# A change to a kernel

A Trainium2 kernel in raw Bass. Each change is traced through the code before it is run; then its result is given, and at the end why.

## The inputs

From the reference program:

~~~python
kernel_name = 'mk_conv_seq_d2_conv_nchw512_r2_78c13a'
~~~

The reference program's inputs, by name, type and shape:

~~~text
x: float32 [2, 256, 32, 32]
L0_conv_bn1_g: float32 [256]
L0_conv_bn1_b: float32 [256]
L0_conv_bn2_g: float32 [256]
L0_conv_bn2_b: float32 [256]
L0_conv_qw: float32 [8, 32, 32]
L0_conv_kw: float32 [8, 32, 32]
L0_conv_vw: float32 [8, 32, 32]
L0_conv_out_w: float32 [256, 256]
L0_conv_out_b: float32 [256]
L0_conv_off_dw_w: float32 [32, 1, 6, 6]
L0_conv_off_dw_b: float32 [32]
L0_conv_off_pw_w: float32 [2, 32]
L0_conv_cpb_w1: float32 [2, 64]
L0_conv_cpb_b1: float32 [64]
L0_conv_cpb_w2: float32 [64, 64]
L0_conv_cpb_b2: float32 [64]
L0_conv_cpb_w3: float32 [64, 1]
L0_conv_cpb_b3: float32 [1]
L0_conv_mlp_w1: float32 [1024, 256]
L0_conv_mlp_b1: float32 [1024]
L0_conv_mlp_w2: float32 [256, 1024]
L0_conv_mlp_b2: float32 [256]
L1_conv_W_qkv: float32 [256, 768]
L1_conv_b_qkv: float32 [768]
L1_conv_W_out: float32 [256, 256]
L1_conv_b_out: float32 [256]
~~~

## The kernel

This version passes the check below. Parts that the changes do not touch are left out, as marked.

~~~python
import concourse.bass as bass
from concourse import mybir
from contextlib import ExitStack
import numpy as np
P = 128
B, C, H, W = 2, 256, 32, 32
N = H * W
CT = C // P
T = B * CT
NH, D = 8, 32
G = B * NH
HP = P // D
KD = 8
J = KD * KD
FT = 4 * C // P
TAPS, STRIDE = 6, 4
PADW, PADR = W + 2, 36
CH = 64
HALF = N // 2
NK = N // P
BN_INV = 1.0 / float(np.sqrt(np.float32(1.0 + 1e-5)))
SCALE = D ** -0.5
CHUNKS, PAIRS = 8, 32
PIECE = 16
AHEADQ, AHEAD1 = 2, 6
HRING, H2RING, BURST, ZRING = 4, 8, 4, 3
PARTS_S = [0, 0, 1, 1, 0, 2]
PARTS_W = [0, 1, 0, 1, 2, 0]
NR = len(PARTS_S)
KROWS = 32 + 16 + NR + 3
Q_STACK, K_STACK = [0, 0, 1], [0, 1, 0]
ROWS = D * len(Q_STACK)
HEADS3, PRING, AHEAD_MAX = 3, 6, 13
QUARTER = N // 4
WS_POOL = 4
SLOTS = G * NK
VEC = {}
# ... lines 38 to 43 left out
NVEC = _at
def build(nc, d, out):
    fp32, bf16, fp16, fp32r = mybir.dt.float32, mybir.dt.bfloat16, mybir.dt.float16, mybir.dt.float32r
    i32 = mybir.dt.int32
    ALU, ACT, AX = mybir.AluOpType, mybir.ActivationFunctionType, mybir.AxisListType
    ctx = ExitStack()
    with ctx:
        def sb(name, shape, dt=fp32):
            return ctx.enter_context(nc.sbuf_tensor(name, shape, dt))
        def sem(name):
            return ctx.enter_context(nc.semaphore(name))
        def dram(name, shape, dt):
            return nc.dram_tensor(name, shape, dt, kind="Internal").ap()
# ... lines 57 to 66 left out
        X = sb("X", [P, T, N])
        XN = sb("XN", [P, T, N])
# ... lines 69 to 76 left out
        wout = late[:, CT * 3 * C:CT * 4 * C].rearrange("p (t n) -> p t n", t=CT)
        bv = sb("bv", [P, NH, D])
        sc = sb("sc", [P, 4])
        pwl = sb("pwl", [P, T, 2, G])
# ... lines 81 to 93 left out
        S = sb("S", [P, G, CHUNKS, W], bf16)
        raw = sb("raw", [P, 2, J // 2 * W])
        U = [late[:, 3 * N + HALF * i:3 * N + HALF * (i + 1)] for i in range(2)]
        V2 = [late[:, 4 * N:4 * N + HALF], sb("V21", [P, HALF])]
        BT = sb("BT", [P, G, HALF])
# ... lines 99 to 121 left out
        ps = ctx.enter_context(nc.psum_tensor("ps", [P, 8 * 512], fp32))
        def bank(i, n=1):
            return ps[:, 512 * i:512 * (i + n)]
        z2 = [bank(2 * i, 2) for i in range(ZRING)]
        V1 = bank(6)
        zb = bank(7)
        def v(name, i=0, n=1):
            a = VEC[name][0] + i
            return vec[:, a:a + n]
        ld_vec, ld_bd, ld_w1, ld_late, ld_w2 = (sem(x) for x in ("ld_vec", "ld_bd", "ld_w1", "ld_late", "ld_w2"))
        ld_x = [sem(f"ld_x{b}") for b in range(B)]
        cleared = sem("cleared")
        dve_chain = sem("dve_chain")
        scales_ready, xn_ready, q_ready, q_saved = (sem(x) for x in ("scales_ready", "xn_ready", "q_ready", "q_saved"))
        xT_ready, xT_saved, conv_ready, gelu_ready = (sem(x) for x in ("xT_ready", "xT_saved", "conv_ready", "gelu_ready"))
        pwl_ready, pw_ready, off_ready, gxy_ready = (sem(x) for x in ("pwl_ready", "pw_ready", "off_ready", "gxy_ready"))
        grid_out, grid_in, w1p_ready, wl1_ready, wl1_saved = (sem(x) for x in ("grid_out", "grid_in", "w1p_ready", "wl1_ready", "wl1_saved"))
        pn_ready, ln_ready, sparts_ready, s_in = (sem(x) for x in ("pn_ready", "ln_ready", "sparts_ready", "s_in"))
        s_out = [sem(f"s_out{a}") for a in range(3)]
        ws_ready, kv_ready, kv_saved, k_ready, v_ready, k_saved, v_saved = (
            sem(x) for x in ("ws_ready", "kv_ready", "kv_saved", "k_ready", "v_ready", "k_saved", "v_saved"))
        abs_ready, hat_ready, ws_pool = sem("abs_ready"), sem("hat_ready"), sem("ws_pool")
        q_copied, qk_ready = sem("q_copied"), sem("qk_ready")
        raw_in, u_ready, v_ready1, z1_added, h1_ready, z2_ready, h2_ready, l3_done = (
            sem(x) for x in ("raw_in", "u_ready", "v_ready1", "z1_added", "h1_ready", "z2_ready", "h2_ready", "l3_done"))
        sf_ready, sf_out, fold_ready, fold_saved, neg_ready = (
            sem(x) for x in ("sf_ready", "sf_out", "fold_ready", "fold_saved", "neg_ready"))
        bias_saved, w3_ready = sem("bias_saved"), sem("w3_ready")
        max_found, max_moved, sum_found, sum_inverted = (sem(x) for x in ("max_found", "max_moved", "sum_found", "sum_inverted"))
        shifted, exped, normed, aT_ready, aT_saved, o_ready, o_saved = (
            sem(x) for x in ("shifted", "exped", "normed", "aT_ready", "aT_saved", "o_ready", "o_saved"))
        y_ready, x1_ready, xn2_ready, hid_ready, hid_saved, m_ready, x2_ready = (
            sem(x) for x in ("y_ready", "x1_ready", "xn2_ready", "hid_ready", "hid_saved", "m_ready", "x2_ready"))
        p_ready, f_hi, f_lo = (sem(x) for x in ("p_ready", "f_hi", "f_lo"))
        parts_out = [sem("parts_out0"), sem("parts_out1")]
        rec_done, qw_scaled, kv_cleared = sem("rec_done"), sem("qw_scaled"), sem("kv_cleared")
        vv_ready, vv_saved = sem("vv_ready"), sem("vv_saved")
        st_in = [sem(f"st_in{i}") for i in range(HEADS3)]
        added, sums_done = sem("added"), sem("sums_done")
        m_hi, m_lo, m_out, m_in, rT_in, ones_ready = sem("m_hi"), sem("m_lo"), sem("m_out"), sem("m_in"), sem("rT_in"), sem("ones_ready")
        sc_ready, mx_ready, st_ready, pr_ready, pv_done, o_done = (
            sem(x) for x in ("sc_ready", "mx_ready", "st_ready", "pr_ready", "pv_done", "o_done"))
        fin_ready, fin_saved, stored = (sem(x) for x in ("fin_ready", "fin_saved", "stored"))
        V = big[:, 0:4, :].rearrange("p a b -> p (a b)").rearrange("p (n j d) -> p n j d", j=NK, n=G)
        rT = XN
        qk3 = sb("qk3", [P, 2, N], fp32r)
        part = [[XN[:, 2 * i + a, :].bitcast(fp32r) for a in range(2)] for i in range(2)]
        QS = [h1h[:, 2 * i:2 * i + 2, :].rearrange("p a b -> p (a b)") for i in range(2)] + [qk3[:, 0, :]]
        KS = [h1l[:, 2 * i:2 * i + 2, :].rearrange("p a b -> p (a b)") for i in range(2)] + [qk3[:, 1, :]]
        PT = [big[:, 4 + i, :] for i in range(PRING)]
        PSUMS = [big[:, 11, :], BT[:, 14:16, :].rearrange("p a b -> p (a b)")]
        OT = [big[:, 10, QUARTER * i:QUARTER * (i + 1)] for i in range(2)]
        orec = [big[:, 10, QUARTER * i:QUARTER * (i + 1)] for i in (2, 3)]
        amax = [sb(f"amax{i}", [P, NK]) for i in range(HEADS3)]
        mparts = [sb(f"mparts{i}", [P, 2, NK], fp32r) for i in range(HEADS3)]
        ones = sb("ones", [P, D])
        out_v = out.rearrange("b (c p) n -> p b c n", p=P)
        x_v = d["x"].rearrange("b (c p) n -> p b c n", p=P)
        block = ctx.enter_context(nc.Block())
        @block.sync
        def _(sp):
            sp.dma_start(vec[:, :], d["vecs"]).then_inc(ld_vec, 16)
            for b in range(B):
                sp.dma_start(X[:, CT * b:CT * (b + 1), :], x_v[:, b]).then_inc(ld_x[b], 16)
            sp.dma_start(ident[:, :], d["ident"]).then_inc(ld_vec, 16)
            sp.dma_start(gridj[:, :], d["gridj"]).then_inc(ld_vec, 16)
            sp.dma_start(gridq[:, :], d["gridq"]).then_inc(ld_vec, 16)
            for h in range(2):
                sp.dma_start(w2[CH * h:CH * (h + 1), :], d["cw2"]).then_inc(ld_w2, 16)
            sp.dma_start(perm[:, :], d["perm"]).then_inc(ld_w2, 16)
            sp.wait_ge(cleared, 3)
            for w, src in ((qw, "qwT"), (kw, "kwT"), (vw, "vwT")):
                for h in range(HP):
                    sp.dma_start(w[D * h:D * (h + 1), :, D * h:D * (h + 1)],
                                 d[src].rearrange("(t h) c o -> h c t o", h=HP)[h]).then_inc(ld_bd, 16)
            sp.wait_ge(gxy_ready, 1)
            sp.dma_start(grid_d, gxy[:, :]).then_inc(grid_out, 16)
            sp.wait_ge(grid_out, 16)
            sp.dma_start(gb[:, :, :].rearrange("p a b -> p (a b)"),
                         grid_d.rearrange("a b -> (a b)").partition_broadcast(P)).then_inc(grid_in, 16)
            sv = s_d.rearrange("a g (m n) -> a m g n", m=8)
            sf = s_f.rearrange("(c g) n -> g c n", c=2)
            def load_raw(g):
                for x in range(2):
                    sp.dma_start(raw[CH * x:CH * (x + 1), :, :], sf[g][:, N * x:N * (x + 1)].partition_broadcast(CH)).then_inc(raw_in, 16)
            def send(a):
                sp.wait_ge(sparts_ready, a + 1)
                sp.dma_start(s_d[a], spt[a][G:2 * G, :]).then_inc(s_out[a], 16)
            def place(r):
                sp.dma_start(S[r:r + 113:16, :, :, :].rearrange("p g a b -> p g (a b)"), sv[PARTS_S[r]]).then_inc(s_in, 16)
# ... lines 212 to 235 left out
                sp.wait_ge(u_ready, 4 * g)
                sp.wait_ge(v_ready1, 2 * g)
                load_raw(g)
            def send_parts(n):
                which, t = n % 2, n // 2
                dst = (q_d, k_d)[which]
                for a, ready in enumerate((f_hi, f_lo)):
                    sp.wait_ge(ready, n + 1)
                    sp.dma_start(dst[a, P * t:P * (t + 1), :], part[which][a].bitcast(fp32)).then_inc(parts_out[which], 16)
            def load_head(n):
                i = n % HEADS3
                for r in range(len(Q_STACK)):
                    sp.dma_start(QS[i][D * r:D * (r + 1), :].bitcast(fp32), q_d[Q_STACK[r], D * n:D * (n + 1), :]).then_inc(st_in[i], 16)
                    sp.dma_start(KS[i][D * r:D * (r + 1), :].bitcast(fp32), k_d[K_STACK[r], D * n:D * (n + 1), :]).then_inc(st_in[i], 16)
            def move_max(n):
                sp.wait_ge(m_lo, n + 1)
                sp.dma_start(m_d[n].rearrange("a (q t) -> q a t", t=NK), mparts[n % HEADS3][:, :, :].bitcast(fp32)).then_inc(m_out, 16)
                sp.wait_ge(m_out, 16 * (n + 1))
                sp.dma_start(QS[n % HEADS3][ROWS:ROWS + 2, :].bitcast(fp32), m_d[n]).then_inc(m_in, 16)
            def place_head(n):
                sp.wait_ge(o_done, n + 1)
                row, t = D * (n % HP), n // HP
                for c in range(4):
                    sp.dma_start(rT[row:row + D, t, QUARTER * c:QUARTER * (c + 1)], OT[n % 2][D * c:D * (c + 1), :]).then_inc(rT_in, 16)
            for n in range(4):
                send_parts(n)
            for i in range(2):
                sp.wait_ge(parts_out[i], 32 * 2)
            for n in range(HEADS3):
                load_head(n)
            for n in range(4, 2 * T):
                send_parts(n)
            for i in range(2):
                sp.wait_ge(parts_out[i], 32 * T)
            move_max(0)
            for n in range(1, G):
                if n + 2 < G:
                    if n >= 2 or n + 2 >= HEADS3:
                        sp.wait_ge(st_ready, NK * (n + 2 - HEADS3 + 1))
                    load_head(n + 2)
                move_max(n)
                place_head(n - 1)
            place_head(G - 1)
            for n in range(T):
                for hf in range(2):
                    sp.wait_ge(fin_saved, 2 * n + hf + 1)
                    sp.dma_start(out_v[:, n // CT, n % CT, HALF * hf:HALF * (hf + 1)],
                                 X[:, n, HALF * hf:HALF * (hf + 1)]).then_inc(stored, 16)
            sp.wait_ge(stored, 16 * 2 * T)
        @block.gpsimd
        def _(pool):
            for m in (qw[:, :, :], kw[:, :, :], vw[:, :, :], qpad[:, :, :], pwl[:, :, :, :]):
                pool.memset(m, 0.0).then_inc(cleared, 1)
            for m in (ks[:, :, :, :], vs[:, :, :, :]):
                pool.memset(m, 0.0).then_inc(kv_cleared, 1)
            pool.wait_ge(ld_vec, 64)
            for i in range(2):
                pool.tensor_copy(S[:, 8 * i:8 * (i + 1), :, :].rearrange("p g a b -> p (g a) b"),
                                 v("one_rows").unsqueeze(2).to_broadcast((P, 8 * CHUNKS, W))).then_inc(cleared, 1)
            pool.wait_ge(q_saved, 2 * T)
            pool.wait_ge(xT_ready, 2 * T)
            for t in range(T):
                row = PADR * t + 1
                pool.tensor_copy(XN[:, t, :].rearrange("p (a b) -> p a b", b=W), qpad[:, row:row + H, 1:1 + W]).then_inc(q_copied, 1)
            for k in range(WS_POOL):
                pool.wait_ge(hat_ready, k + 2)
                pool.tensor_tensor(wsm[:, k, :], wsm[:, k, :], hx[:, :], ALU.mult).then_inc(ws_pool, 1)
            pool.wait_ge(kv_ready, 1)
            for m in range(1, PAIRS * G, 2):
                c, w, hf = m % PAIRS // 4, m % 4 // 2, m % 2
                if m % PIECE == 1:
                    pool.wait_ge(u_ready, 2 * (m // PIECE + 1))
                if m >= HRING:
                    pool.wait_ge(z2_ready, m - HRING + 1)
                if m >= 2:
                    pool.wait_ge(h1_ready, m - 1)
                shape, i = (P, 2, HALF // W, W), m // PIECE % 2
                r5 = "p (w y c q) -> p w y c q"
                u, a = (x[:, :].rearrange(r5, w=2, y=2, c=4)[:, w, :, c % 4, :] for x in (U[i], V2[i]))
                pool.tensor_tensor(h1[m % HRING].rearrange("p (y a b) -> p y a b", y=2, b=W), u.unsqueeze(2).to_broadcast(shape),
                                   a[:, :, HALF // W * hf:HALF // W * (hf + 1)].unsqueeze(3).to_broadcast(shape),
                                   ALU.add).then_inc(z1_added, 1)
            for u in range(G):
                pr = prob[u % 4].rearrange("p (i j) -> p i j", j=J)
                pool.wait_ge(sum_inverted, u + 1)
                pool.tensor_tensor(pr, pr, srec[u % 2][:, :].unsqueeze(2).to_broadcast((P, NK, J)), ALU.mult).then_inc(normed, 1)
            pool.wait_ge(ld_late, 16 * 6)
            pool.tensor_scalar(wqkv[:, :, 0:C], wqkv[:, :, 0:C], SCALE, None, ALU.mult).then_inc(qw_scaled, 1)
            pool.tensor_scalar(v("bq", 0, CT), v("bq", 0, CT), SCALE, None, ALU.mult).then_inc(qw_scaled, 1)
            pool.memset(ones[:, :], 1.0).then_inc(ones_ready, 1)
            pool.wait_ge(ones_ready, 1)
            for i in range(HEADS3):
                pool.tensor_copy(KS[i][ROWS:ROWS + 2, :], ones[ROWS:ROWS + 2, 0:1].to_broadcast((2, N))).then_inc(ones_ready, 1)
            pool.wait_ge(ones_ready, 1 + HEADS3)
            def max_parts(n):
                pool.wait_ge(mx_ready, NK * (n + 1))
                if n >= HEADS3:
                    pool.wait_ge(m_out, 16 * (n - HEADS3 + 1))
                hi, lo = (mparts[n % HEADS3][:, a, :] for a in range(2))
                pool.tensor_copy(hi, amax[n % HEADS3][:, :]).then_inc(m_hi, 1)
                pool.wait_ge(m_hi, n + 1)
                pool.tensor_tensor(lo, amax[n % HEADS3][:, :], hi.bitcast(fp32), ALU.subtract).then_inc(m_lo, 1)
            max_parts(0)
            for j in range(SLOTS // 2):
                if j % 4 == 1 and j // 4 + 1 < G:
                    max_parts(j // 4 + 1)
                pool.wait_ge(pr_ready, 2 * j + 2)
                if j >= 2:
                    pool.wait_ge(sums_done, j - 1)
                pool.tensor_tensor(PSUMS[j % 2], PT[2 * j % PRING], PT[(2 * j + 1) % PRING], ALU.add).then_inc(added, 1)
        @block.scalar
        def _(act):
# ... lines 348 to 365 left out
            for i in range(NK + 1):
                dst, src, pixel = (hx[:, :], gb[:, 0, :], v("px")) if i == 0 else (wsm[:, i - 1, :], gb[:, 1, :], v("py", i - 1))
                act.activation(dst, src, ACT.Abs, scale=-1.0, bias=pixel).then_inc(abs_ready, 1)
                act.wait_ge(abs_ready, i + 1)
                act.activation(dst, dst, ACT.Relu, scale=-1.0, bias=1.0).then_inc(hat_ready, 1)
            def piece(p, d):
                half = HALF // 4 * (p % 2)
                return raw[:, d, :].rearrange("p (k n) -> p k n", k=4)[:, :, half:half + HALF // 4]
            def first_sums(p):
                act.wait_ge(raw_in, 32 * (p // 2 + 1))
                if p >= 2:
                    act.wait_ge(h1_ready, PIECE * (p - 1))
                act.activation(U[p % 2][:, :].rearrange("p (k n) -> p k n", k=4), piece(p, 0), ACT.Identity,
                               scale=v("cw1x")).then_inc(u_ready, 1)
                act.activation(V2[p % 2][:, :].rearrange("p (k n) -> p k n", k=4), piece(p, 1), ACT.Identity,
                               scale=v("cw1y"), bias=v("cb1")).then_inc(u_ready, 1)
            def first_bounds(p):
                if p > 0:
                    act.wait_ge(h1_ready, PIECE * p - 1)
                act.activation(V1.rearrange("p (k n) -> p k n", k=4), piece(p, 1), ACT.Identity, scale=neg[:, 0:1],
                               bias=neg[:, 1:2]).then_inc(v_ready1, 1)
# ... lines 387 to 402 left out
            def relu2(m):
                act.activation(h2[m % H2RING], z2[m % ZRING], ACT.Relu, bias=v("cb2") if m % 2 else 0.0).then_inc(h2_ready, 1)
            for m in range(PAIRS * G):
                act.wait_ge(z2_ready, m + 1)
# ... lines 407 to 414 left out
            for u in range(G + 2):
                if u < G:
                    act.wait_ge(shifted, u + 1)
                    act.activation(prob[u % 4], prob[u % 4], ACT.Exp).then_inc(exped, 1)
                if u >= 2:
                    e = u - 2
                    t, i = e // 4, e % 4
                    act.wait_ge(aT_ready, e + 1)
                    if i == 0 and t >= 2:
                        act.wait_ge(o_ready, t - 1)
                    act.activation(att[t % 2][:, :, :, P * i:P * (i + 1)], bank(2 + e % 2).rearrange("p (h c q) -> p h c q", h=2, c=2),
                                   ACT.Identity).then_inc(aT_saved, 1)
                    if i == 1 and t >= 1:
                        act.wait_ge(o_ready, t)
                        act.activation(ao[:, t - 1, :], bank(4 + 2 * ((t - 1) % 2), 2), ACT.Identity).then_inc(o_saved, 1)
# ... lines 430 to 432 left out
                for ct in range(CT):
                    b, hf = n // 2, n % 2
                    act.wait_ge(x1_ready, CT * n + ct + 1)
                    act.activation(XN[:, CT * b + ct, HALF * hf:HALF * (hf + 1)], X[:, CT * b + ct, HALF * hf:HALF * (hf + 1)],
                                   ACT.Identity, scale=sc[:, CT + ct:CT + ct + 1], bias=v("bn2_b", ct)).then_inc(xn2_ready, 1)
            for n in range(T):
                for f in range(FT):
                    act.wait_ge(hid_ready, FT * n + f + 1)
                    act.activation(hm[:, f, :], bank(f % 4), ACT.Gelu, bias=v("mlp_b1", f)).then_inc(hid_saved, 1)
            act.wait_ge(qw_scaled, 2)
            for n in range(2 * T):
                which, t = n % 2, n // 2
                i = n % 2
                act.wait_ge(p_ready, n + 1)
                if n >= 2:
                    act.wait_ge(f_lo, n - 1)
                    act.wait_ge(parts_out[i], 32 * (n // 2))
                act.activation(part[i][0], bank(2 * i, 2), ACT.Identity, bias=v(("bq", "bk")[which], t % CT)).then_inc(f_hi, 1)
            for s in range(SLOTS):
                act.wait_ge(st_ready, s + 1)
                if s >= PRING:
                    act.wait_ge(pv_done, s - PRING + 1)
                    act.wait_ge(added, (s - PRING) // 2 + 1)
                act.activation(PT[s % PRING], bank(2 + 2 * (s % 2), 2), ACT.Exp).then_inc(pr_ready, 1)
        @block.vector
        def _(dve):
            chain = [0]
            def link(ins):
                chain[0] += 1
                ins.then_inc(dve_chain, 1)
                dve.wait_ge(dve_chain, chain[0])
            dve.wait_ge(ld_vec, 64)
            dve.tensor_scalar(sc[:, 0:CT], v("bn1_g", 0, CT), BN_INV, None, ALU.mult).then_inc(scales_ready, 1)
            dve.tensor_scalar(sc[:, CT:2 * CT], v("bn2_g", 0, CT), BN_INV, None, ALU.mult)
            dve.tensor_scalar(neg[:, :], v("cw1y", 0, 2), -1.0, None, ALU.mult).then_inc(neg_ready, 1)
            dve.wait_ge(fold_ready, 1)
            dve.tensor_copy(w1s[:, :], bank(7)[0:2, 0:CH]).then_inc(fold_saved, 1)
            dve.wait_ge(fold_saved, 1)
            link(dve.tensor_copy(w1p[:, 0, :], w1s[:, :]))
            link(dve.tensor_tensor(w1r[:, :], w1s[:, :], w1p[:, 0, :], ALU.subtract))
            link(dve.tensor_copy(w1p[:, 1, :], w1r[:, :]))
            link(dve.tensor_tensor(w1p[:, 2, :], w1r[:, :], w1p[:, 1, :], ALU.subtract))
            dve.tensor_copy(w1f[:, :, :], w1p[:, :, :]).then_inc(w1p_ready, 1)
            dve.wait_ge(cleared, 5)
            for h in range(HP):
                for t in range(T):
                    last = dve.tensor_copy(pwl[D * h:D * (h + 1), t, :, HP * t + h], vec[D * h:D * (h + 1), VEC["pw"][0]:VEC["pw"][0] + 2])
            last.then_inc(pwl_ready, 1)
            for r in range(2 * T):
                t, hf = r // 2, r % 2
                dve.wait_ge(q_ready, r + 1)
                row = PADR * t + 1 + (H // 2) * hf
                dve.tensor_copy(qpad[:, row:row + H // 2, 1:1 + W], bank(r).rearrange("p (a b) -> p a b", b=W)).then_inc(q_saved, 1)
            dve.wait_ge(q_saved, 2 * T)
            for tap in range(TAPS * TAPS):
                ky, kx = tap // TAPS, tap % TAPS
                src = qpad[:, ky:ky + STRIDE * (T * 9 - 1) + 1:STRIDE, kx:kx + STRIDE * (KD - 1) + 1:STRIDE]
                if tap == 0:
                    link(dve.tensor_scalar(conv[:, :, :], src, v("dw_w", 0), None, ALU.mult))
                else:
                    link(dve.scalar_tensor_tensor(conv[:, :, :], src, v("dw_w", tap), conv[:, :, :], ALU.mult, ALU.add))
            dve.sem_inc(conv_ready, 1)
# ... lines 495 to 502 left out
            link(dve.tensor_tensor(pos.rearrange(r3, j=J), gridq[:, :].unsqueeze(1).to_broadcast(shape),
                                   npos[:, :].unsqueeze(2).to_broadcast(shape), ALU.subtract))
            dve.tensor_scalar(pp, pos, 0.0, None, ALU.max).then_inc(pn_ready, 1)
            dve.tensor_scalar(pn, pos, -1.0, 0.0, ALU.mult, ALU.max).then_inc(pn_ready, 1)
            link(dve.memset(w3s[:, :], 0.0))
            for h in range(2):
# ... lines 509 to 526 left out
            def bound1(m):
                c, w, hf = m % PAIRS // 4, m % 4 // 2, m % 2
                shape = (P, 2, HALF // W, W)
                r5 = "p (w y c q) -> p w y c q"
                u, b = (x.rearrange(r5, w=2, y=2, c=4)[:, w, :, c % 4, :] for x in (U[m // PIECE % 2][:, :], V1))
                dve.tensor_tensor(h1[m % HRING].rearrange("p (y a b) -> p y a b", y=2, b=W), u.unsqueeze(2).to_broadcast(shape),
                                  b[:, :, HALF // W * hf:HALF // W * (hf + 1)].unsqueeze(3).to_broadcast(shape), ALU.max).then_inc(h1_ready, 1)
            def relu1(m):
                dve.wait_ge(z1_added, m // 2 + 1)
                dve.tensor_scalar(h1[m % HRING], h1[m % HRING], 0.0, None, ALU.max).then_inc(h1_ready, 1)
            dve.sem_inc(bias_saved, 1)
            dve.wait_ge(kv_ready, 1)
            for m in range(PAIRS * G + AHEAD1):
                if m < PAIRS * G:
# ... lines 541 to 543 left out
                    if m % 2 == 1:
                        relu1(m)
                    else:
                        if m >= HRING:
                            dve.wait_ge(z2_ready, m - HRING + 1)
                        bound1(m)
                g = (m - AHEAD1 + 1) // PAIRS - 1
                if g >= 0 and (m - AHEAD1 + 1) % PAIRS == 0:
                    dve.wait_ge(l3_done, PAIRS // BURST * (g + 1))
                    dve.tensor_copy(BT[:, g, :], zb).then_inc(bias_saved, 1)
            dve.wait_ge(bias_saved, G + 1)
            shape = (P, NK, J)
            for u in range(G + 1):
                if u < G:
                    sim = bank(u % 2).rearrange("p (i j) -> p i j", j=J)
                    dve.wait_ge(qk_ready, u + 1)
                    dve.tensor_reduce(smax[u % 2][:, :], sim, AX.X, ALU.max).then_inc(max_found, 1)
                if u >= 1:
                    pr = prob[(u - 1) % 4].rearrange("p (i j) -> p i j", j=J)
                    dve.wait_ge(exped, u)
                    dve.tensor_reduce(ssum[(u - 1) % 2][:, :], pr, AX.X, ALU.add).then_inc(sum_found, 1)
                if u < G:
                    dve.wait_ge(max_found, u + 1)
# ... lines 567 to 580 left out
                for ct in range(CT):
                    r = CT * n + ct
                    xs = X[:, CT * b + ct, HALF * hf:HALF * (hf + 1)]
                    dve.wait_ge(y_ready, r + 1)
                    dve.scalar_tensor_tensor(xs, bank(r % 4), v("out_b", ct), xs, ALU.add, ALU.add).then_inc(x1_ready, 1)
            for n in range(T):
                b, hf = n // 2, n % 2
                for ct in range(CT):
                    r = CT * n + ct
                    xs = X[:, CT * b + ct, HALF * hf:HALF * (hf + 1)]
                    dve.wait_ge(m_ready, r + 1)
                    dve.wait_ge(xn2_ready, r + 1)
                    dve.scalar_tensor_tensor(xs, bank(4 + r % 4), v("mlp_b2", ct), xs, ALU.add, ALU.add).then_inc(x2_ready, 1)
            def value(n):
                b, jt = n // NK, n % NK
                dve.wait_ge(vv_ready, n + 1)
                dve.tensor_tensor(V[:, NH * b:NH * (b + 1), jt, :], bank(4 + n % 4)[:, 0:C].rearrange("p (n d) -> p n d", d=D),
                                  bv[:, :, :], ALU.add).then_inc(vv_saved, 1)
            def maxes(x):
                n, it = x // NK, x % NK
                dve.wait_ge(sc_ready, x + 1)
                if it == 0 and n >= HEADS3:
                    dve.wait_ge(m_lo, n - HEADS3 + 1)
                dve.tensor_reduce(amax[n % HEADS3][:, it:it + 1], bank(0, 2), AX.X, ALU.max, negate=True).then_inc(mx_ready, 1)
            def divide(n):
                dve.wait_ge(pv_done, NK * (n + 1))
                dve.wait_ge(sums_done, NK // 2 * (n + 1))
                dve.reciprocal(orec[n % 2], bank(6 + n % 2)[:, QUARTER:2 * QUARTER]).then_inc(rec_done, 1)
                dve.wait_ge(rec_done, n + 1)
                if n >= 2:
                    dve.wait_ge(rT_in, 64 * (n - 1))
                dve.tensor_tensor(OT[n % 2], bank(6 + n % 2)[:, 0:QUARTER], orec[n % 2], ALU.mult).then_inc(o_done, 1)
            dve.wait_ge(qw_scaled, 2)
            for n in range(2 * T):
                which, t = n % 2, n // 2
                i = n % 2
                dve.wait_ge(f_hi, n + 1)
                dve.scalar_tensor_tensor(part[i][1], bank(2 * i, 2), v(("bq", "bk")[which], t % CT), part[i][0].bitcast(fp32),
                                         ALU.add, ALU.subtract).then_inc(f_lo, 1)
            for x in range(NK):
                value(2 * x)
                value(2 * x + 1)
                maxes(x)
            for x in range(NK, SLOTS + 2 * NK + 1):
                if x < SLOTS:
                    maxes(x)
                n = (x - NK - AHEAD_MAX - 3) // NK
                if n >= 0 and (x - NK - AHEAD_MAX - 3) % NK == 0:
                    divide(n)
            for n in range(2 * T):
                b, ct, hf = n // 4, n // 2 % 2, n % 2
                xs = X[:, CT * b + ct, HALF * hf:HALF * (hf + 1)]
                dve.wait_ge(fin_ready, n + 1)
                dve.scalar_tensor_tensor(xs, bank(n % 4), v("b_out", ct), xs, ALU.add, ALU.add).then_inc(fin_saved, 1)
        @block.tensor
        def _(pe):
            pe.wait_ge(ld_vec, 64)
            pe.wait_ge(ld_w2, 16 * 3)
            pe.matmul(bank(7)[0:2, 0:CH], v("cw1y", 0, 2)[0:CH, :], w2[0:CH, :], start=True, stop=False)
            pe.matmul(bank(7)[0:2, 0:CH], v("zero", 0, 2)[0:CH, :], ident[0:CH, 0:CH], start=False, stop=True).then_inc(fold_ready, 1)
            pe.wait_ge(ld_bd, 16 * 3 * HP)
            for t in range(T):
# ... lines 643 to 645 left out
                for hf in range(2):
                    pe.matmul(bank(2 * t + hf), qw[:, t % CT, :], XN[:, t, HALF * hf:HALF * (hf + 1)],
                              start=True, stop=True).then_inc(q_ready, 1)
            pe.wait_ge(ld_vec, 64)
            for r in range(2 * T):
# ... lines 651 to 671 left out
            for k in range(NK):
                if k < WS_POOL:
                    pe.wait_ge(ws_pool, k + 1)
                else:
                    pe.wait_ge(ws_ready, k + 1 - WS_POOL)
                for t in range(T):
                    for h in range(HP):
                        g = HP * t + h
                        last = pe.matmul(ps[D * h:D * (h + 1), 512 + J * t:512 + J * (t + 1)],
                                         xnT[:, t, P * k + D * h:P * k + D * (h + 1)], wsm[:, k, J * g:J * (g + 1)],
                                         start=(k == 0 and t == 0), stop=(k == NK - 1), skip_group_check=True)
            last.then_inc(kv_ready, 1)
            pe.wait_ge(kv_saved, 1)
            for t in range(T):
                last = pe.matmul(bank(2)[:, J * t:J * (t + 1)], kw[:, t % CT, :], kvs[:, t, :], start=True, stop=True)
            last.then_inc(k_ready, 1)
            for t in range(T):
                for i in range(2):
                    last = pe.matmul(bank(3)[J * i:J * (i + 1), P * t:P * (t + 1)], kvs[:, t, :], vw[:, t % CT, :],
                                     start=True, stop=True)
            last.then_inc(v_ready, 1)
            def offset(m):
                g, c, w, hf = m // PAIRS, m % PAIRS // 4, m % 4 // 2, m % 2
                rows = HALF // W
                for y in range(2):
                    for x in range(2):
                        pe.matmul(z2[m % ZRING][CH * y:CH * (y + 1), HALF * x:HALF * (x + 1)],
                                  wl1[CH * x:CH * x + KROWS, 2 * w + y, :],
                                  S[CH * x:CH * x + KROWS, g, c, rows * hf:rows * (hf + 1)].unsqueeze(2).to_broadcast((KROWS, rows, W)),
                                  start=True, stop=False, skip_group_check=True)
            def layer2(m):
                for y in range(2):
                    for x in range(2):
                        last = pe.matmul(z2[m % ZRING][CH * y:CH * (y + 1), HALF * x:HALF * (x + 1)], w2[CH * x:CH * (x + 1), :],
                                         h1[m % HRING][CH * x:CH * (x + 1), HALF * y:HALF * (y + 1)],
                                         start=(m % 2 == 1), stop=True, skip_group_check=True)
                last.then_inc(z2_ready, 1)
            def layer3(m):
                a = 31 - 2 * (m % PAIRS // 2)
                for k in range(4):
                    last = pe.matmul(zb[32 * k:32 * (k + 1), :], w3s[:, a:a + 32],
                                     h2[(m + k // 2) % H2RING][:, HALF * (k % 2):HALF * (k % 2 + 1)],
                                     start=(m % PAIRS == 0), stop=(m % PAIRS == PAIRS - 2))
                return last
            pe.wait_ge(w3_ready, 1)
            pe.wait_ge(wl1_saved, 1)
# ... lines 718 to 720 left out
            for m in range(PAIRS * G + AHEADQ):
# ... lines 722 to 728 left out
                n = m - AHEADQ + 1
                if n > 0 and n % BURST == 0:
                    if n % PAIRS == BURST:
                        pe.wait_ge(bias_saved, n // PAIRS + 1)
# ... lines 733 to 736 left out
            def sims(u):
                t, i = u // 4, u % 4
                if u >= 2:
                    pe.wait_ge(shifted, u - 1)
                sim = bank(u % 2).rearrange("p (f h j) -> p f h j", f=2, h=HP)
                for h in range(HP):
                    pe.matmul(sim[:, :, h, :], BT[:, HP * t + h, P * i:P * (i + 1)], perm[:, :],
                              start=(h == 0), stop=False, skip_group_check=True)
                for hf in range(2):
                    last = pe.matmul(bank(u % 2)[:, 256 * hf:256 * (hf + 1)], XN[:, t, P * (4 * hf + i):P * (4 * hf + i + 1)],
                                     ks[:, t, :, :].rearrange("p h j -> p (h j)"), start=False, stop=True, skip_group_check=True)
                last.then_inc(qk_ready, 1)
            def values(t):
                pe.wait_ge(aT_saved, 4 * (t + 1))
                if t >= 2:
                    pe.wait_ge(o_saved, t - 1)
                for hf in range(2):
                    for c in range(2):
                        a = 512 * (4 + 2 * (t % 2) + hf)
                        last = pe.matmul(ps[2 * D * c:2 * D * (c + 1), a:a + HALF], vs[:, t, c, :], att[t % 2][:, hf, c, :],
                                         start=True, stop=True)
                last.then_inc(o_ready, 1)
            pe.wait_ge(h2_ready, PAIRS * G)
# ... lines 760 to 765 left out
            for u in range(G):
                if u + 2 < G:
                    sims(u + 2)
                if u % 4 == 0 and u > 0:
                    values(u // 4 - 1)
                pe.wait_ge(normed, u + 1)
# ... lines 772 to 779 left out
            for n in range(T):
                b, hf = n // 2, n % 2
                for ct in range(CT):
                    r = CT * n + ct
                    if r >= 4:
                        pe.wait_ge(x1_ready, r - 3)
                    for kt in range(CT):
                        last = pe.matmul(bank(r % 4), outw[:, kt, P * ct:P * (ct + 1)], ao[:, CT * b + kt, HALF * hf:HALF * (hf + 1)],
                                         start=(kt == 0), stop=(kt == CT - 1))
                    last.then_inc(y_ready, 1)
            pe.wait_ge(x1_ready, 2 * T)
            for n in range(T):
                b, hf = n // 2, n % 2
                pe.wait_ge(xn2_ready, CT * (n + 1))
                for f in range(FT):
                    r = FT * n + f
                    if r >= 4:
                        pe.wait_ge(hid_saved, r - 3)
                    for kt in range(CT):
                        last = pe.matmul(bank(f % 4), m1[:, kt, P * f:P * (f + 1)], XN[:, CT * b + kt, HALF * hf:HALF * (hf + 1)],
                                         start=(kt == 0), stop=(kt == CT - 1))
                    last.then_inc(hid_ready, 1)
                for ct in range(CT):
# ... lines 803 to 813 left out
            pe.wait_ge(qw_scaled, 2)
            for n in range(2 * T):
                which, t = n % 2, n // 2
                b, mt = t // CT, t % CT
                if n >= 2:
                    pe.wait_ge(f_lo, n - 1)
                for hf in range(2):
                    for kt in range(CT):
                        last = pe.matmul(bank(2 * (n % 2) + hf), wv[:, kt, which, P * mt:P * (mt + 1)],
                                         X[:, CT * b + kt, HALF * hf:HALF * (hf + 1)], start=(kt == 0), stop=(kt == CT - 1))
                last.then_inc(p_ready, 1)
            def value(n):
                b, jt = n // NK, n % NK
                if n >= 4:
                    pe.wait_ge(vv_saved, n - 3)
                for kt in range(CT):
                    last = pe.matmul(bank(4 + n % 4)[:, 0:C], X[:, CT * b + kt, P * jt:P * (jt + 1)], wv[:, kt, 2, :],
                                     start=(kt == 0), stop=(kt == CT - 1))
                last.then_inc(vv_ready, 1)
            def along(x):
                n, it = x // NK, x % NK
                if it == 0:
                    pe.wait_ge(st_in[n % HEADS3], 96 * (n // HEADS3 + 1))
                if x >= 1:
                    pe.wait_ge(mx_ready, x)
                for hf in range(2):
                    last = pe.matmul(bank(hf), QS[n % HEADS3][0:ROWS, it:it + NK * (P - 1) + 1:NK],
                                     KS[n % HEADS3][0:ROWS, HALF * hf:HALF * (hf + 1)], start=True, stop=True)
                last.then_inc(sc_ready, 1)
            def across(s):
                n, kt = s // NK, s % NK
                if kt == 0:
                    pe.wait_ge(m_in, 16 * (n + 1))
                if s >= 2:
                    pe.wait_ge(pr_ready, s - 1)
                for hf in range(2):
                    last = pe.matmul(bank(2 + 2 * (s % 2) + hf), KS[n % HEADS3][0:ROWS + 2, P * kt:P * (kt + 1)],
                                     QS[n % HEADS3][0:ROWS + 2, HALF * hf:HALF * (hf + 1)], start=True, stop=True)
                last.then_inc(st_ready, 1)
            def weigh(s):
                n, kt = s // NK, s % NK
                if kt == 0 and n >= 2:
                    pe.wait_ge(o_done, n - 1)
                pe.wait_ge(pr_ready, s + 1)
                for c in range(4):
                    last = pe.matmul(bank(6 + n % 2)[D * c:D * (c + 1), 0:QUARTER], V[:, n, kt, :],
                                     PT[s % PRING][:, QUARTER * c:QUARTER * (c + 1)],
                                     start=(kt == 0), stop=(kt == NK - 1), skip_group_check=True)
                last.then_inc(pv_done, 1)
            def sums(j):
                n = j // (NK // 2)
                pe.wait_ge(added, j + 1)
                for c in range(4):
                    last = pe.matmul(bank(6 + n % 2)[D * c:D * (c + 1), QUARTER:2 * QUARTER], ones[:, :],
                                     PSUMS[j % 2][:, QUARTER * c:QUARTER * (c + 1)],
                                     start=False, stop=(j % (NK // 2) == NK // 2 - 1), skip_group_check=True)
                last.then_inc(sums_done, 1)
            pe.wait_ge(f_lo, 2 * T)
            for x in range(NK):
                value(2 * x)
                value(2 * x + 1)
                along(x)
            for x in range(NK, AHEAD_MAX):
                along(x)
            pe.wait_ge(vv_saved, 2 * NK)
            pe.wait_ge(ones_ready, 1 + HEADS3)
            for s in range(SLOTS + 4):
                if s < SLOTS:
                    across(s)
                if s + AHEAD_MAX < SLOTS:
                    along(s + AHEAD_MAX)
                if s % 2 == 1:
                    if 0 <= s - 3 < SLOTS:
                        weigh(s - 3)
                        weigh(s - 2)
                    if s >= 5:
                        sums((s - 5) // 2)
            pe.wait_ge(mx_ready, SLOTS)
            pe.wait_ge(pr_ready, SLOTS)
            for n in range(2 * T):
                b, ct, hf = n // 4, n // 2 % 2, n % 2
                if n % 4 == 0:
                    pe.wait_ge(rT_in, 64 * NH * (b + 1))
                if n >= 4:
                    pe.wait_ge(fin_saved, n - 3)
                for kt in range(CT):
                    last = pe.matmul(bank(n % 4), wout[:, kt, P * ct:P * (ct + 1)], rT[:, CT * b + kt, HALF * hf:HALF * (hf + 1)],
                                     start=(kt == 0), stop=(kt == CT - 1))
                last.then_inc(fin_ready, 1)
def kernel(**inputs):
    import numpy as _np
    import concourse.bacc as _bacc
    from concourse import mybir as _mybir
    from concourse.bass_utils import run_bass_kernel_spmd as _run
    a = {k: _np.asarray(v) for k, v in inputs.items()}
    L0, L1 = "L0_conv_", "L1_conv_"
    def col(x):
        return x.reshape(-1, P).T
    def rep(x, n):
        return _np.tile(x, (n, 1))
    bqkv = a[L1 + "b_qkv"].reshape(NH, 3, D)
    part = _np.arange(P)
    vecs = _np.concatenate([
        col(a[L0 + "bn1_g"]), col(a[L0 + "bn1_b"]), col(a[L0 + "bn2_g"]), col(a[L0 + "bn2_b"]), col(a[L0 + "out_b"]),
        col(a[L0 + "mlp_b2"]), col(a[L1 + "b_out"]), col(a[L0 + "mlp_b1"]),
        rep(a[L0 + "off_dw_w"].reshape(D, TAPS * TAPS), HP), rep(a[L0 + "off_dw_b"].reshape(D, 1), HP),
# ... lines 920 to 932 left out
    perm = _np.zeros((P, P), _np.float32)
    for row in range(P):
        k, c, w, y = row // 32, row % 32 // 4, row % 4 // 2, row % 2
        perm[row, J * (k // 2) + 8 * (4 * (k % 2) + 2 * w + y) + c] = 1.0
    j = _np.arange(J)
    gq = (2.0 * _np.arange(W, dtype=_np.float32) / _np.float32(W - 1) - 1.0).astype(_np.float32)
    arrays = {
        "x": a["x"].reshape(B, C, N), "vecs": vecs, "ident": _np.eye(P, dtype=_np.float32),
        "gridj": _np.concatenate([_np.tile(j % KD, (G, 1)), _np.tile(j // KD, (G, 1))]).astype(_np.float32),
        "gridq": _np.tile(gq, (2 * G, 1)),
# ... lines 943 to 945 left out
        "out_wT": a[L0 + "out_w"].T, "m1T": a[L0 + "mlp_w1"].T, "m2T": a[L0 + "mlp_w2"].T,
        "wqkv": a[L1 + "W_qkv"].reshape(C, NH, 3, D).transpose(0, 2, 1, 3).reshape(C, 3 * C), "wout": a[L1 + "W_out"], "bv": bqkv[:, 2],
    }
    arrays = {k: _np.ascontiguousarray(v) for k, v in arrays.items()}
    nc = _bacc.Bacc("TRN2", target_bir_lowering=False, num_devices=1)
    d = {k: nc.dram_tensor("in_" + k, v.shape, _mybir.dt.from_np(v.dtype), kind="ExternalInput").ap() for k, v in arrays.items()}
    out = nc.dram_tensor("out", (B, C, N), _mybir.dt.float32, kind="ExternalOutput").ap()
    build(nc, d, out)
    r = _run(nc, [{"in_" + k: v for k, v in arrays.items()}], core_ids=[0])
    return _np.asarray(r.results[0]["out"]).reshape(B, C, H, W)
~~~

## The check

Each version is built for the chip and then run in the instruction-level simulator with its race detector on. The run must end, and the outputs must be finite and agree with the reference within bounds. A version can fail by a data race, a semaphore race, a deadlock, NaN or inf, wrong values, a read of memory that it has not written, or a refusal by the build. The simulator fills memory that was never written with NaN and refuses most reads of bytes that still belong to an earlier tile. The race detector takes semaphore waits and drains, with what follows from them, as order. Queue order serves between TensorE's matmuls and transposes, except in the row-tile case below; on another engine it does not order a compute instruction's write after an earlier compute instruction's read, whatever the distance. It also counts as data races, when nothing orders them, two engines on one PSUM bank and 32-partition quadrant, reads included; two matmuls from different row tiles of one tiling mode into one bank and quadrant; and two Pool instructions in which different Q7 cores both read or both write the same 16 partitions, the cores being counted from each operand's start partition. A wait on an engine's compute instruction covers its earlier compute instructions. Most reads of SBUF or PSUM bytes last written under another tensor's name are refused, padding included.

## Change 1, to the kernel above

~~~diff
--- before.py
+++ after.py
@@ -156,9 +156,10 @@
         parts_out = [sem("parts_out0"), sem("parts_out1")]
         rec_done, qw_scaled, kv_cleared = sem("rec_done"), sem("qw_scaled"), sem("kv_cleared")
         vv_ready, vv_saved = sem("vv_ready"), sem("vv_saved")
+        rT_in = [sem(f"rT_in{i}") for i in range(2)]
         st_in = [sem(f"st_in{i}") for i in range(HEADS3)]
         added, sums_done = sem("added"), sem("sums_done")
-        m_hi, m_lo, m_out, m_in, rT_in, ones_ready = sem("m_hi"), sem("m_lo"), sem("m_out"), sem("m_in"), sem("rT_in"), sem("ones_ready")
+        m_hi, m_lo, m_out, m_in, ones_ready = sem("m_hi"), sem("m_lo"), sem("m_out"), sem("m_in"), sem("ones_ready")
         sc_ready, mx_ready, st_ready, pr_ready, pv_done, o_done = (
             sem(x) for x in ("sc_ready", "mx_ready", "st_ready", "pr_ready", "pv_done", "o_done"))
         fin_ready, fin_saved, stored = (sem(x) for x in ("fin_ready", "fin_saved", "stored"))
@@ -177,6 +178,10 @@
         ones = sb("ones", [P, D])
         out_v = out.rearrange("b (c p) n -> p b c n", p=P)
         x_v = d["x"].rearrange("b (c p) n -> p b c n", p=P)
+        def along_banks(x):
+            return 2 * (x % 2 if x < AHEAD_MAX else 2 * (x - AHEAD_MAX) % 3)
+        def across_banks(s):
+            return 2 * ((2 * s + 1) % 3)
         block = ctx.enter_context(nc.Block())
         @block.sync
         def _(sp):
@@ -256,7 +261,7 @@
                 sp.wait_ge(o_done, n + 1)
                 row, t = D * (n % HP), n // HP
                 for c in range(4):
-                    sp.dma_start(rT[row:row + D, t, QUARTER * c:QUARTER * (c + 1)], OT[n % 2][D * c:D * (c + 1), :]).then_inc(rT_in, 16)
+                    sp.dma_start(rT[row:row + D, t, QUARTER * c:QUARTER * (c + 1)], OT[n % 2][D * c:D * (c + 1), :]).then_inc(rT_in[n % 2], 16)
             for n in range(4):
                 send_parts(n)
             for i in range(2):
@@ -267,14 +272,14 @@
                 send_parts(n)
             for i in range(2):
                 sp.wait_ge(parts_out[i], 32 * T)
-            move_max(0)
-            for n in range(1, G):
-                if n + 2 < G:
-                    if n >= 2 or n + 2 >= HEADS3:
-                        sp.wait_ge(st_ready, NK * (n + 2 - HEADS3 + 1))
+            for n in range(G):
+                move_max(n)
+                if n >= 2:
+                    place_head(n - 2)
+                if HEADS3 <= n + 2 < G:
+                    sp.wait_ge(st_ready, NK * (n + 2 - HEADS3 + 1))
                     load_head(n + 2)
-                move_max(n)
-                place_head(n - 1)
+            place_head(G - 2)
             place_head(G - 1)
             for n in range(T):
                 for hf in range(2):
@@ -453,7 +458,7 @@
                 if s >= PRING:
                     act.wait_ge(pv_done, s - PRING + 1)
                     act.wait_ge(added, (s - PRING) // 2 + 1)
-                act.activation(PT[s % PRING], bank(2 + 2 * (s % 2), 2), ACT.Exp).then_inc(pr_ready, 1)
+                act.activation(PT[s % PRING], bank(across_banks(s), 2), ACT.Exp).then_inc(pr_ready, 1)
         @block.vector
         def _(dve):
             chain = [0]
@@ -601,14 +606,14 @@
                 dve.wait_ge(sc_ready, x + 1)
                 if it == 0 and n >= HEADS3:
                     dve.wait_ge(m_lo, n - HEADS3 + 1)
-                dve.tensor_reduce(amax[n % HEADS3][:, it:it + 1], bank(0, 2), AX.X, ALU.max, negate=True).then_inc(mx_ready, 1)
+                dve.tensor_reduce(amax[n % HEADS3][:, it:it + 1], bank(along_banks(x), 2), AX.X, ALU.max, negate=True).then_inc(mx_ready, 1)
             def divide(n):
                 dve.wait_ge(pv_done, NK * (n + 1))
                 dve.wait_ge(sums_done, NK // 2 * (n + 1))
                 dve.reciprocal(orec[n % 2], bank(6 + n % 2)[:, QUARTER:2 * QUARTER]).then_inc(rec_done, 1)
                 dve.wait_ge(rec_done, n + 1)
                 if n >= 2:
-                    dve.wait_ge(rT_in, 64 * (n - 1))
+                    dve.wait_ge(rT_in[n % 2], 64 * (n // 2))
                 dve.tensor_tensor(OT[n % 2], bank(6 + n % 2)[:, 0:QUARTER], orec[n % 2], ALU.mult).then_inc(o_done, 1)
             dve.wait_ge(qw_scaled, 2)
             for n in range(2 * T):
@@ -834,20 +839,24 @@
                 n, it = x // NK, x % NK
                 if it == 0:
                     pe.wait_ge(st_in[n % HEADS3], 96 * (n // HEADS3 + 1))
-                if x >= 1:
-                    pe.wait_ge(mx_ready, x)
+                if AHEAD_MAX + 2 <= x:
+                    pe.wait_ge(pr_ready, x - AHEAD_MAX - 1)
+                elif x >= 2:
+                    pe.wait_ge(mx_ready, x - 1 + (x == AHEAD_MAX))
                 for hf in range(2):
-                    last = pe.matmul(bank(hf), QS[n % HEADS3][0:ROWS, it:it + NK * (P - 1) + 1:NK],
+                    last = pe.matmul(bank(along_banks(x) + hf), QS[n % HEADS3][0:ROWS, it:it + NK * (P - 1) + 1:NK],
                                      KS[n % HEADS3][0:ROWS, HALF * hf:HALF * (hf + 1)], start=True, stop=True)
                 last.then_inc(sc_ready, 1)
             def across(s):
                 n, kt = s // NK, s % NK
                 if kt == 0:
                     pe.wait_ge(m_in, 16 * (n + 1))
-                if s >= 2:
-                    pe.wait_ge(pr_ready, s - 1)
+                if s - 1 + AHEAD_MAX < SLOTS:
+                    pe.wait_ge(mx_ready, AHEAD_MAX + s - 1 + (s > 0))
+                else:
+                    pe.wait_ge(pr_ready, s - 2)
                 for hf in range(2):
-                    last = pe.matmul(bank(2 + 2 * (s % 2) + hf), KS[n % HEADS3][0:ROWS + 2, P * kt:P * (kt + 1)],
+                    last = pe.matmul(bank(across_banks(s) + hf), KS[n % HEADS3][0:ROWS + 2, P * kt:P * (kt + 1)],
                                      QS[n % HEADS3][0:ROWS + 2, HALF * hf:HALF * (hf + 1)], start=True, stop=True)
                 last.then_inc(st_ready, 1)
             def weigh(s):
@@ -878,22 +887,21 @@
             pe.wait_ge(vv_saved, 2 * NK)
             pe.wait_ge(ones_ready, 1 + HEADS3)
             for s in range(SLOTS + 4):
+                if s + AHEAD_MAX < SLOTS:
+                    along(s + AHEAD_MAX)
                 if s < SLOTS:
                     across(s)
-                if s + AHEAD_MAX < SLOTS:
-                    along(s + AHEAD_MAX)
-                if s % 2 == 1:
-                    if 0 <= s - 3 < SLOTS:
-                        weigh(s - 3)
-                        weigh(s - 2)
-                    if s >= 5:
-                        sums((s - 5) // 2)
+                if 0 <= s - 2 < SLOTS:
+                    weigh(s - 2)
+                if s % 2 == 1 and s >= 5:
+                    sums((s - 5) // 2)
             pe.wait_ge(mx_ready, SLOTS)
             pe.wait_ge(pr_ready, SLOTS)
             for n in range(2 * T):
                 b, ct, hf = n // 4, n // 2 % 2, n % 2
                 if n % 4 == 0:
-                    pe.wait_ge(rT_in, 64 * NH * (b + 1))
+                    for i in range(2):
+                        pe.wait_ge(rT_in[i], 32 * NH * (b + 1))
                 if n >= 4:
                     pe.wait_ge(fin_saved, n - 3)
                 for kt in range(CT):
~~~

### Trace

1. The diff, hunk by hunk.
- `rT_in` becomes two semaphores, indexed by head parity.
- `along_banks` and `across_banks` are new and pick PSUM bank pairs out of banks 0-5.
- `place_head` increments `rT_in[n % 2]`.
- The sync loop becomes `move_max(n)`, `place_head(n-2)`, then `load_head(n+2)`, with two placements after the loop.
- Exp and `maxes` read the new banks; `divide` waits `rT_in[n % 2]` for `64 * (n // 2)`.
- `along` and `across` get new banks and new waits.
- The main PE loop puts `along` before `across`, and runs `weigh(s-2)` on every s.
- The last PE stage waits on both `rT_in`.

2. Bank ring. SLOTS = 16*8 = 128 and AHEAD_MAX = 13. For x >= 13 with s = x-13, `2 * (x - AHEAD_MAX) % 3` groups as (2s)%3, and across uses (2s+1)%3. The allocation index is therefore k = 2s for along and 2s+1 for across, on pair k%3. By hand:
- along(13) takes banks 0-1, across(0) banks 2-3.
- along(14) takes 4-5, across(1) 0-1.
- along(15) takes 2-3, across(2) 4-5.
Each pair is reused after three allocations. Writer and reader call the same function, so they agree.

3. Is each pair read out before `along` rewrites it?
- x = 0, 1 use banks 0-3 after `pe.wait_ge(f_lo, 2 * T)`, and each f_lo follows its f_hi.
- x = 2..12 wait mx_ready x-1, which covers maxes(x-2), the former user of that pair.
- x = 13 waits mx_ready 13, covering maxes(12) on banks 0-1.
- x = 14 takes banks 4-5, last used by `value`; `vv_saved, 2 * NK` was awaited before the loop.
- x >= 15 has former user k-3 = across(s-2), and `pr_ready, x - AHEAD_MAX - 1` is s-1, so exp(s-2) is done. For x = 15 that is pr_ready 1, exp(0) on banks 2-3.

4. The same for `across`.
- s = 0 waits mx_ready 12: banks 2-3 were last read by maxes(11).
- s = 1 waits 14: banks 0-1, maxes(13).
- A middle s = 50 waits 63, so maxes(62) is done, and k = 101 has former user k = 98 = along(62).
- s = 115 waits 128, covering along(127).
- s = 116 has k = 233 on banks 4-5. Index 230 would be along(128), which does not exist; the previous user is k = 227 = across(113). The wait pr_ready 114 covers exp(113).
- s = 117 has k = 235, previous user across(114), and waits 115.
Thus no two engines meet on a bank in this ring. The Trainium skill's PSUM page makes even reads by two engines on one bank and quadrant a collision; ACT and DVE read different pairs, and reuse is ordered through PE's waits.

5. Operands. The reads span two adjacent banks from an even bank of at most 4. Each matmul writes one bank with 512 fp32 columns. All these matmuls start at partition 0, so no row-tile change arises.

6. weigh and sums share bank 6+n%2. Can the `start` of weigh wipe a sum? The Trainium skill's PSUM page says that such a start clears bits over the bank in the written quadrants. weigh(8n) is issued at s = 8n+2, and the first sums of that head, j = 4n, at s = 8n+5. The sums of head n-1 end at s = 8n+3, in the other bank. Reuse by head n+2 waits `o_done`. The last trips are weigh(127) at s = 129 and sums(63) at s = 131, within `SLOTS + 4`. PT slots still wait for pv_done and added.

7. m_in. `move_max(n)` now precedes the wait for st_ready 8n. Could its increments mix with those of `move_max(n-1)`, which across(8n-8) awaits as 16n? The Trainium skill's DMA page warns of exactly this when two DMAs in flight share a semaphore. `move_max(n)` waits m_lo n+1, from max_parts(n), which Pool runs at j = 4n-3, after its j = 4n-4 trip waited pr_ready 8n-6. That means exp(8n-7), hence across(8n-7), which PE issues after across(8n-8) has waited m_in 16n. For n = 1: pr_ready 2, exp(1), and across(0) had its m_in 16. The chain closes it.

8. QS rows 96-97. move_max(n) overwrites the row of head n-3, whose readers end at st_ready 8(n-2). The previous sync trip waited st_ready 8(n-1). For n = 3, trip 2 waited 16. For n = 15 no recent wait exists, as trip 14 loads nothing; trip 13 waited 104 = 8*13, exactly head 12's end. load_head(n+2) overwrites head n-1's rows after st_ready 8n, and that PE wait covers the earlier along reads too.

9. rT_in. divide(2) waits rT_in[0] 64, head 0; divide(3) waits rT_in[1] 64, head 1; divide(15) waits 448, heads 1..13. place_head(n) follows o_done n+1, and divide(n) had already waited for head n-2 on that semaphore, so increments of two heads never overlap on one. The final waits 32*8 = 256 and 512 are four and eight heads per parity; head 8's increments follow divide(8)'s wait for 256.

10. Deadlock: sync trip n needs divide(n-2).
- divide(n-2) sits on DVE after maxes(8n+8), whose along is issued at s = 8n-5.
- It also needs weigh(8n-9) at s = 8n-7 and sums(4n-5) at s = 8n-5.
- That along begins head n+1, loaded in trip n-1 after st_ready 8n-8. across(8n-8) needs move_max(n-1). Both are earlier in sync.
- divide(n-2) waits for place_head(n-4), issued in trip n-2.
For n = 2: divide(0) after maxes(24), s = 11, with head 3 loaded in trip 1.

11. Does DVE blocked in divide(n) stop PE from the sums it needs? divide(n) follows maxes(8n+24). across(8n+12) needs mx_ready 8n+25, already given; across(8n+13) is the first to stall. sums(4n+3) is issued at s = 8n+11, before that. Pool's add 4n+3 needs max_parts(n+1), whose mx_ready 8n+16 came earlier, and pr_ready 8n+8. exp(s) needs weigh(s-6), issued at s-4, and an add whose sums lie further back.
weigh(8n) at s = 8n+2 waits o_done n-1, from divide(n-2), fed by s = 8n-5.
No cycle appears.

12. DVE reuse. The reciprocal rewrites orec[n%2] after the multiply of n-2; `rec_done` awaited in divide(n-1) covers it. OT waits for rT_in. place_head writes XN only after `parts_out` was awaited for all parts.

13. Weighing. Lines 212-235 and others are omitted; the changed names show no other printed use. Bank reuse, counts and cycles all close. The riskiest access is the second DMA on m_in issued ahead of the st_ready wait; it is closed by `pool.wait_ge(pr_ready, 2 * j + 2)` ahead of `max_parts`. The forecast is a pass.

Verdict before the run: it passes the check (chance of passing: 88 in 100).

### Result

The version passed the check.

## Why change 1 passed

A near version failed with a data race:

~~~text
PsumBankConflict: PSUM bank conflict (core 0): DVE READ(ps) and the earlier PE WRITE(ps) both use PSUM bank 0, partitions 0-31, and nothing orders them: the earlier instruction is PE instruction #4717 and engine DVE is only synchronized with PE instructions through #4716.
Prior Instruction I-12112 :  PE Matmult wait:S[mx_ready]>=12 out=[dt.float32@ps_set:[[4096, 128], [1, 512]]] in=[dt.float32r@h1l_set+1024:[[2048, 96], [1, 512]], dt.float32r@h1h_set+1029:[[2048, 96], [8, 128]]] start_tensor_calc=True stop_tensor_calc=True tile_size=(128, 128) tile_position=(0, 0) 
[cut]
~~~

From that version to this one (the hunks that bear on the fault; 4 others are left out):

~~~diff
--- before.py
+++ after.py
@@ -842,5 +843,5 @@
                     pe.wait_ge(pr_ready, x - AHEAD_MAX - 1)
                 elif x >= 2:
-                    pe.wait_ge(mx_ready, min(x - 1, AHEAD_MAX))
+                    pe.wait_ge(mx_ready, x - 1 + (x == AHEAD_MAX))
                 for hf in range(2):
                     last = pe.matmul(bank(along_banks(x) + hf), QS[n % HEADS3][0:ROWS, it:it + NK * (P - 1) + 1:NK],
~~~

The riskiest spot is the seam between the two bank schemes. `along_banks` alternates banks 0-1 and 2-3 below x = 13. From there the bank ring of three pairs begins, and `along(13)` gets `2 * (0 % 3)` = bank 0. `along(12)` also used banks 0-1, because 12 is even, so the write of `along(13)` must follow `maxes(12)`. That is mx_ready 13, one more than the x - 1 that suffices for x = 2 to 12. `pe.wait_ge(mx_ready, x - 1 + (x == AHEAD_MAX))` asks for 13.

The near version had `min(x - 1, AHEAD_MAX)`, which is 12 at x = 13. Its message shows that matmul: `wait:S[mx_ready]>=12`, bank 0, and operand `h1h_set+1029`, which is QS[1] with it = 5, so x = 13. DVE was synchronized only through PE #4716, likely the last matmul of `along(12)`, so the DVE read is likely `maxes(12)`.

The rule is in the message, and the PSUM page agrees: two engines on one bank and quadrant without order collide. From x = 15 on, the wait on pr_ready x - 14 covers the Exp that last read the pair. The near run stops at this conflict, so it says nothing about the split of `rT_in`.

On a chip. No chip run of this version is shown, and a pass in the simulator leaves that open.

The trace in hindsight. The forecast was right. Step 3 decided it: "x = 13 waits mx_ready 13, covering maxes(12) on banks 0-1" is exactly the value that the near version lacked, 12 against 13. Step 4's waits for s = 0, 1, 50, 115, 116 and 117 recount to 12, 14, 63, 128, 114 and 115. Step 13 named the second DMA on m_in as the riskiest access; the near run broke at the seam of step 3 instead, a matter of ranking. The pass settles, for the simulator, the doubts on m_in, the per-parity `rT_in` counts and the deadlock chains of steps 7, 9, 10 and 11. Step 13 noted left-out lines but rested nothing on them.

To carry over. When a change switches a PSUM buffer from one rotation to another partway through a loop, recompute the wait at the first trip of the new rotation from the last user of that bank, since the old trip-minus-one count can be one short there.
